# Two-layer graph network kernel: fusing the weight products that share a left operand into 512-column matmuls, with the PSUM layout, waits and TensorE order rearranged to suit

A Trainium2 kernel in raw Bass, reviewed for correctness before it was run.

## The reference

~~~python
import numpy as np
import jax
import jax.numpy as jnp
def _softmax(x, axis=-1):
    return jax.nn.softmax(x, axis=axis)
def _gelu(x):
    return jax.nn.gelu(x, approximate=True)
def _silu(x):
    return jax.nn.silu(x)
def _sigmoid(x):
    return jax.nn.sigmoid(x)
def _layernorm(x, axis=-1, eps=1e-05):
    m = jnp.mean(x, axis=axis, keepdims=True)
    v = jnp.var(x, axis=axis, keepdims=True)
    return (x - m) / jnp.sqrt(v + eps)
def _scatter_add(tgt, idx, src, axis=0):
    return tgt.at[idx].add(src)
def _segment_sum(src, seg, n):
    return jax.ops.segment_sum(src, seg, n)
kernel_name = 'mk_adj_resnorm_d2_adj_r2_fb0e44'
def setup_inputs(seed: int=0):
    np.random.seed(seed)
    _w = jnp.asarray
    def _rec_inputs():
        import jax
        import jax.numpy as jnp
        _gk = jax.random.key(seed)
        x = -0.0002928 + 1 * jax.random.normal(jax.random.fold_in(_gk, 1), (32, 256, 256), jnp.float32)
        _w = (1.0 + jnp.arange(256, dtype=jnp.float32)) ** (-0.5)
        _w = _w / _w.mean()
        _pij = jnp.clip(0.015625 * _w[:, None] * _w[None, :], 0.0, 1.0)
        _a = jax.random.uniform(jax.random.fold_in(_gk, 2), (32, 256, 256)) < _pij
        _a = jnp.logical_or(_a, jnp.swapaxes(_a, -1, -2))
        _a = jnp.logical_or(_a, jnp.eye(256, dtype=bool))
        _af = _a.astype(jnp.float32)
        _af = _af * jax.random.uniform(jax.random.fold_in(_gk, 3), (32, 256, 256), jnp.float32, 0.05, 1)
        adj = _af
        return (x, adj)
    x, adj = _rec_inputs()
    def _L0_gnn_setup():
        import jax, jax.numpy as jnp
        import numpy as np
        B, N, DIN, DOUT, K = (4, 1024, 256, 256, 3)
        key = jax.random.key(seed)
        ks = jax.random.split(key, 8)
        X = jax.random.normal(ks[0], (B, N, DIN), dtype=jnp.float32)
        A = jax.random.uniform(ks[1], (B, N, N), dtype=jnp.float32)
        Wv = jax.random.normal(ks[2], (DIN, DOUT), dtype=jnp.float32) * 0.02
        bv = jax.random.normal(ks[3], (DOUT,), dtype=jnp.float32) * 0.02
        aw = jax.random.normal(ks[4], (2 * DOUT, 1), dtype=jnp.float32) * 0.05
        ab = jax.random.normal(ks[5], (1,), dtype=jnp.float32) * 0.05
        Wk = jax.random.normal(ks[6], (K, DIN, DOUT), dtype=jnp.float32) * 0.02
        bk = jax.random.normal(ks[7], (K, DOUT), dtype=jnp.float32) * 0.02
        return {'X': X, 'A': A, 'Wv': Wv, 'bv': bv, 'aw': aw, 'ab': ab, 'Wk': Wk, 'bk': bk}
    _L0_gnn_all = _L0_gnn_setup()
    _L0_gnn_in = {k: v for k, v in _L0_gnn_all.items() if k in ('Wv', 'bv', 'aw', 'ab', 'Wk', 'bk')}
    del _L0_gnn_all
    def _L1_gnn_setup():
        import jax, jax.numpy as jnp
        import numpy as np
        EPS = 1e-06
        key = jax.random.key(seed)
        k1, k2, k3 = jax.random.split(key, 3)
        B, N, F, O = (8, 2048, 256, 256)
        x = jax.random.normal(k1, (B, N, F), dtype=jnp.float32)
        adj = jax.random.uniform(k2, (B, N, N), dtype=jnp.float32)
        W = jax.random.normal(k3, (O, 2 * F), dtype=jnp.float32) * (1.0 / np.sqrt(2 * F))
        return {'x': x, 'adj': adj, 'W': W}
    _L1_gnn_all = _L1_gnn_setup()
    _L1_gnn_in = {k: v for k, v in _L1_gnn_all.items() if k in ('W',)}
    del _L1_gnn_all
    return {'x': x, 'adj': adj, 'L0_gnn_Wv': _L0_gnn_in['Wv'], 'L0_gnn_bv': _L0_gnn_in['bv'], 'L0_gnn_aw': _L0_gnn_in['aw'], 'L0_gnn_ab': _L0_gnn_in['ab'], 'L0_gnn_Wk': _L0_gnn_in['Wk'], 'L0_gnn_bk': _L0_gnn_in['bk'], 'L1_gnn_W': _L1_gnn_in['W']}
def reference(x, adj, L0_gnn_Wv, L0_gnn_bv, L0_gnn_aw, L0_gnn_ab, L0_gnn_Wk, L0_gnn_bk, L1_gnn_W):
    import jax
    import jax.numpy as jnp
    def _L0_gnn_ref(X, A, Wv, bv, aw, ab, Wk, bk):
        import jax, jax.numpy as jnp
        import numpy as np
        B, N, DIN, DOUT, K = (4, 1024, 256, 256, 3)
        d = Wv.shape[1]
        Xw = X @ Wv + bv
        sj = Xw @ aw[:d, 0]
        si = Xw @ aw[d:, 0]
        e = jax.nn.leaky_relu(sj[:, None, :] + si[:, :, None] + ab[0], negative_slope=0.2)
        alpha_matrix = A * jnp.exp(e)
        transition = alpha_matrix / (jnp.sum(alpha_matrix, axis=-1, keepdims=True) + 1e-12)
        H = jnp.zeros(X.shape[:-1] + (d,), dtype=X.dtype)
        Xk = X
        for k in range(Wk.shape[0]):
            H = H + Xk @ Wk[k] + bk[k]
            Xk = jnp.einsum('bij,bjd->bid', transition, Xk)
        return jax.nn.relu(H)
    def _L1_gnn_ref(x, adj, W):
        import jax, jax.numpy as jnp
        import numpy as np
        EPS = 1e-06
        deg = jnp.sum(adj, axis=-1, keepdims=True)
        agg = jnp.einsum('bij,bjf->bif', adj, x) / jnp.maximum(deg, EPS)
        cat = jnp.concatenate([x, agg], axis=2)
        out = jnp.einsum('bnf,of->bno', cat, W)
        return jax.nn.relu(out)
    x = _layernorm(x + _L0_gnn_ref(x, adj, L0_gnn_Wv, L0_gnn_bv, L0_gnn_aw, L0_gnn_ab, L0_gnn_Wk, L0_gnn_bk), axis=-1)
    x = _layernorm(x + _L1_gnn_ref(x, adj, L1_gnn_W), axis=-1)
    return x
_drawn_inputs = setup_inputs
def setup_inputs(seed=0):
    import zlib
    import numpy as np
    out = dict(_drawn_inputs(seed))
    spreads = {}
    factors = {'L0_gnn_Wv': 3.249, 'L0_gnn_bv': 8.0, 'L0_gnn_aw': 3.373}
    for name, (base, spread) in spreads.items():
        noise = np.random.default_rng([zlib.crc32(name.encode()), seed]).standard_normal(out[name].shape)
        drawn = base * np.exp(spread * noise) if base else spread * noise
        out[name] = jnp.asarray(drawn.astype(out[name].dtype))
    for name, factor in factors.items():
        out[name] = (out[name] * factor).astype(out[name].dtype)
    return out
~~~

## The kernel before

This version passed the check below.

~~~python
import concourse.bass as bass
from concourse import mybir
from contextlib import ExitStack
def build(nc, x_in, adj_in, wv_in, bv_in, aw_in, ab_in, wk_in, bk_in, w1_in, out):
    f32, f32r = mybir.dt.float32, mybir.dt.float32r
    ALU, ACT, AX = mybir.AluOpType, mybir.ActivationFunctionType, mybir.AxisListType
    GRAPHS, N, D = x_in.shape
    P = 128
    NB = N // P
    DB = D // P
    LN_EPS, SUM_EPS, DEG_EPS, SLOPE = 1e-5, 1e-12, 1e-6, 0.2
    COLS = 4
    SJ, SI, SI_SLOPED = 0, 1, 2
    XSLOTS = 4
    UNROLL = 4
    FIRST_LOOPED = 2
    LOOPED = (GRAPHS - 2 - FIRST_LOOPED) // UNROLL * UNROLL
    BEFORE = list(range(-2, FIRST_LOOPED))
    AFTER = list(range(FIRST_LOOPED + LOOPED, GRAPHS + 2))
    x_rows = x_in.rearrange("g (b p) d -> g p b d", p=P)
    adj_rows = adj_in.rearrange("g (b p) d -> g p b d", p=P)
    out_rows = out.rearrange("g (b p) d -> g p b d", p=P)
    def here(base, c):
        return not isinstance(base, int) or 0 <= c < GRAPHS
    def done(base, c):
        return base + (c + 1)
    def landed(base, c, slots):
        return base * (16 // slots) + 16 * (c // slots + 1)
    ctx = ExitStack()
    with ctx:
        def sb(name, shape, dt=f32):
            return ctx.enter_context(nc.sbuf_tensor(name, shape, dt))
        def sem(name):
            return ctx.enter_context(nc.semaphore(name))
        x = sb("x", [P, XSLOTS, NB, D])
        adj = sb("adj", [P, 2, NB, N])
        xt_hi, xt_lo = sb("xt_hi", [P, 4, DB, N], f32r), sb("xt_lo", [P, 4, DB, N], f32r)
        u_hi, u_lo = sb("u_hi", [P, 2, NB, D], f32r), sb("u_lo", [P, 2, NB, D], f32r)
        v_hi, v_lo = sb("v_hi", [P, NB, D], f32r), sb("v_lo", [P, NB, D], f32r)
        tt_hi, tt_lo = sb("tt_hi", [P, NB, N], f32r), sb("tt_lo", [P, NB, N], f32r)
        bt_hi, bt_lo = sb("bt_hi", [P, 2, NB, N], f32r), sb("bt_lo", [P, 2, NB, N], f32r)
        x1t_hi, x1t_lo = sb("x1t_hi", [P, DB, N], f32r), sb("x1t_lo", [P, DB, N], f32r)
        g_hi, g_lo = sb("g_hi", [P, NB, D], f32r), sb("g_lo", [P, NB, D], f32r)
        steep, gentle = sb("steep", [P, NB, N]), sb("gentle", [P, NB, N])
        trans = sb("trans", [P, NB, N])
        badj = sb("badj", [P, NB, N])
        y1 = sb("y1", [P, NB, D])
        x1 = sb("x1", [P, 2, NB, D])
        y2 = sb("y2", [P, NB, D])
        res = sb("res", [P, 2, NB, D])
        scores = sb("scores", [P, NB, COLS])
        row_sum, row_inv = sb("row_sum", [P, NB]), sb("row_inv", [P, NB])
        deg, deg_inv = sb("deg", [P, NB]), sb("deg_inv", [P, NB])
        deg_scratch = sb("deg_scratch", [P, NB, N])
        bn1, bn2 = sb("bn1", [P, NB, 6]), sb("bn2", [P, NB, 6])
        mv1, mv2 = sb("mv1", [P, NB, 2]), sb("mv2", [P, NB, 2])
        ln_var, ln_rstd, ln_shift = (sb(f"ln_{name}", [P, 2, NB]) for name in ("var", "rstd", "shift"))
        w2_hi, w2_lo = sb("w2_hi", [P, DB, D + COLS], f32r), sb("w2_lo", [P, DB, D + COLS], f32r)
        w1_hi, w1_lo = sb("w1_hi", [P, DB, D], f32r), sb("w1_lo", [P, DB, D], f32r)
        w0_hi, w0_lo = sb("w0_hi", [P, DB, D], f32r), sb("w0_lo", [P, DB, D], f32r)
        wx_hi, wx_lo = sb("wx_hi", [P, DB, D], f32r), sb("wx_lo", [P, DB, D], f32r)
        wa_hi, wa_lo = sb("wa_hi", [P, DB, D], f32r), sb("wa_lo", [P, DB, D], f32r)
        wk = sb("wk", [P, 3, DB, D])
        wv = sb("wv", [P, DB, D])
        wcat = sb("wcat", [P, D // P, 2 * D])
        aw = sb("aw", [P, 2, D])
        bv, ab, bk = sb("bv", [P, D]), sb("ab", [P, 1]), sb("bk", [P, 3, D])
        bias01, bias = sb("bias01", [P, D]), sb("bias", [P, D])
        w2s = sb("w2s", [P, DB, COLS])
        score_scratch = sb("score_scratch", [P, 6, D])
        const_parts, score_const = sb("const_parts", [P, 3]), sb("score_const", [P, COLS])
        minus_half, minus_one, ln_eps = sb("minus_half", [P, NB]), sb("minus_one", [P, NB]), sb("ln_eps", [P, NB])
        ident = sb("ident", [P, P])
        def bank(name, shape):
            return ctx.enter_context(nc.psum_tensor(name, shape, f32))
        u_ps = bank("u_ps", [P, 2, 512])
        v_ps = bank("v_ps", [P, NB, D])
        h_ps = bank("h_ps", [P, NB, D])
        g_ps = bank("g_ps", [P, NB, D])
        o_ps = bank("o_ps", [P, NB, D])
        ta_ps = bank("ta_ps", [P, 2, 256])
        tb_ps = bank("tb_ps", [P, 2, 256])
        sj_ps = u_ps[:, :, 384:512]
        s_x = [sem(f"s_x{i}") for i in range(XSLOTS)]
        s_adj = [sem(f"s_adj{i}") for i in range(2)]
        s_res = [sem(f"s_res{i}") for i in range(2)]
        s_wk = [sem(f"s_wk{i}") for i in range(3)]
        s_wcat, s_wv, s_const_in, s_bk = sem("s_wcat"), sem("s_wv"), sem("s_const_in"), sem("s_bk")
        s_ident0, s_ident, s_half = sem("s_ident0"), sem("s_ident"), sem("s_half")
        s_wt = sem("s_wt")
        s_whi, s_wlo = sem("s_whi"), sem("s_wlo")
        W2, W2_COLS, W1, W0, WX, WA = range(1, 7)
        s_cols, s_parts, s_const = sem("s_cols"), sem("s_parts"), sem("s_const")
        s_bias01, s_bias = sem("s_bias01"), sem("s_bias")
        p_xt, p_u, p_sj, p_tt, p_bt = sem("p_xt"), sem("p_u"), sem("p_sj"), sem("p_tt"), sem("p_bt")
        p_v, p_h, p_x1t, p_g, p_o = sem("p_v"), sem("p_h"), sem("p_x1t"), sem("p_g"), sem("p_o")
        a_xt, a_u, a_tt, a_bt = sem("a_xt"), sem("a_u"), sem("a_tt"), sem("a_bt")
        a_v, a_x1t, a_g, a_exp, a_deg = sem("a_v"), sem("a_x1t"), sem("a_g"), sem("a_exp"), sem("a_deg")
        v_xt, v_u, v_tt, v_bt = sem("v_xt"), sem("v_u"), sem("v_tt"), sem("v_bt")
        v_v, v_x1t, v_g = sem("v_v"), sem("v_x1t"), sem("v_g")
        v_degc, v_deg = sem("v_degc"), sem("v_deg")
        v_alpha, v_sum, v_inv, v_exp = sem("v_alpha"), sem("v_sum"), sem("v_inv"), sem("v_exp")
        v_hb, v_y1, v_mv1 = sem("v_hb"), sem("v_y1"), sem("v_mv1")
        v_y2, v_mv2 = sem("v_y2"), sem("v_mv2")
        g_t, g_badj, g_x1, g_res = sem("g_t"), sem("g_badj"), sem("g_x1"), sem("g_res")
        block = ctx.enter_context(nc.Block())
        @block.sync
        def _(sp):
            def load_x(base, c):
                if not here(base, c):
                    return
                if here(base, c - XSLOTS):
                    sp.wait_ge(v_y1, done(base, c - XSLOTS))
                sp.dma_start(x[:, c % XSLOTS], x_rows[base + c]).then_inc(s_x[c % XSLOTS], 16)
            def load_adj(base, c):
                if not here(base, c):
                    return
                if here(base, c - 2):
                    sp.wait_ge(v_alpha, done(base, c - 2))
                    sp.wait_ge(g_badj, done(base, c - 2))
                sp.dma_start(adj[:, c % 2], adj_rows[base + c]).then_inc(s_adj[c % 2], 16)
            def store(base, c):
                if here(base, c):
                    sp.wait_ge(g_res, done(base, c))
                    sp.dma_start(out_rows[base + c], res[:, c % 2]).then_inc(s_res[c % 2], 16)
            def iteration(base, k):
                load_x(base, k + 2)
                load_adj(base, k + 2)
                store(base, k - 2)
            def load_wk(i):
                sp.dma_start(wk[:, i], wk_in[i].rearrange("(b p) d -> p b d", p=P)).then_inc(s_wk[i], 16)
            load_x(0, 0)
            load_wk(2)
            load_adj(0, 0)
            load_x(0, 1)
            load_wk(1)
            sp.dma_start(wcat[:], w1_in.rearrange("(b p) f -> p b f", p=P)).then_inc(s_wcat, 16)
            load_wk(0)
            load_adj(0, 1)
            for k in BEFORE[2:]:
                iteration(0, k)
            with sp.Fori(0, LOOPED // UNROLL) as group:
                for k in range(FIRST_LOOPED, FIRST_LOOPED + UNROLL):
                    iteration(group * UNROLL, k)
            for k in AFTER:
                iteration(0, k)
            for slot in range(2):
                sp.wait_ge(s_res[slot], landed(0, GRAPHS - 2 + slot, 2))
        @block.gpsimd
        def _(gp):
            nc.gpsimd.memset(ident[:], 0.0).then_inc(s_ident0, 1)
            nc.gpsimd.memset(minus_half[:], -0.5).then_inc(s_half, 1)
            nc.gpsimd.memset(minus_one[:], -1.0).then_inc(s_half, 1)
            nc.gpsimd.memset(ln_eps[:], LN_EPS).then_inc(s_half, 1)
            gp.wait_ge(s_ident0, 1)
            nc.gpsimd.affine_select(out=ident[:], in_=ident[:], compare_op=ALU.not_equal, fill=1.0, base=0,
                                    pattern=[[-1, P]], channel_multiplier=1).then_inc(s_ident, 1)
            gp.wait_ge(s_half, 3)
            def normalise(layer, mv, src, dst, finished):
                nc.gpsimd.tensor_tensor(ln_var[:, layer], mv[:, :, 1], ln_eps[:], ALU.add)
                nc.gpsimd.tensor_tensor(ln_shift[:, layer], mv[:, :, 0], minus_one[:], ALU.mult)
                gp.drain()
                nc.gpsimd.tensor_tensor(ln_rstd[:, layer], ln_var[:, layer], minus_half[:], ALU.pow)
                gp.drain()
                nc.gpsimd.tensor_tensor(ln_shift[:, layer], ln_shift[:, layer], ln_rstd[:, layer], ALU.mult)
                gp.drain()
                for b in range(NB):
                    last = nc.gpsimd.tensor_scalar(dst[:, b], src[:, b], ln_rstd[:, layer, b:b + 1], ln_shift[:, layer, b:b + 1],
                                                   ALU.mult, ALU.add)
                last.then_inc(finished, 1)
            def iteration(base, k):
                if here(base, k + 1):
                    gp.wait_ge(v_deg, done(base, k + 1))
                    if here(base, k):
                        gp.wait_ge(p_bt, done(base, k))
                    nc.gpsimd.tensor_tensor(badj[:], adj[:, (k + 1) % 2],
                                            deg_inv[:, :, None].broadcast_to([P, NB, N]), ALU.mult).then_inc(g_badj, 1)
                if here(base, k - 2):
                    gp.wait_ge(v_mv2, done(base, k - 2))
                    if here(base, k - 4):
                        gp.wait_ge(s_res[k % 2], landed(base, k - 4, 2))
                    normalise(1, mv2, y2[:], res[:, k % 2], g_res)
                if here(base, k + 1):
                    gp.wait_ge(v_inv, done(base, k + 1))
                    nc.gpsimd.tensor_tensor(trans[:], trans[:], row_inv[:, :, None].broadcast_to([P, NB, N]),
                                            ALU.mult).then_inc(g_t, 1)
                if here(base, k):
                    gp.wait_ge(v_mv1, done(base, k))
                    normalise(0, mv1, y1[:], x1[:, k % 2], g_x1)
            for k in BEFORE:
                iteration(0, k)
            with gp.Fori(0, LOOPED // UNROLL) as group:
                for k in range(FIRST_LOOPED, FIRST_LOOPED + UNROLL):
                    iteration(group * UNROLL, k)
            for k in AFTER:
                iteration(0, k)
        @block.scalar
        def _(act):
            def high(dst, src, finished):
                nc.scalar.activation(dst, src, ACT.Copy).then_inc(finished, 1)
            act.dma_start(wv[:], wv_in.rearrange("(b p) d -> p b d", p=P)).then_inc(s_wv, 16)
            act.dma_start(aw[:], aw_in.rearrange("(h d) one -> one h d", d=D).broadcast_to([P, 2, D])).then_inc(s_wv, 16)
            act.dma_start(bv[:], bv_in.rearrange("(one d) -> one d", one=1).broadcast_to([P, D])).then_inc(s_const_in, 16)
            act.dma_start(ab[:], ab_in.rearrange("(one d) -> one d", one=1).broadcast_to([P, 1])).then_inc(s_const_in, 16)
            act.dma_start(bk[:], bk_in.rearrange("(one k) d -> one k d", one=1).broadcast_to([P, 3, D])).then_inc(s_bk, 16)
            def exponentials(base, c):
                act.wait_ge(p_sj, done(base, c))
                for b in range(NB):
                    nc.scalar.activation(steep[:, b].rearrange("p (j q) -> p j q", q=P), sj_ps, ACT.Exp,
                                         bias=scores[:, b, SI:SI + 1])
                    last = nc.scalar.activation(gentle[:, b].rearrange("p (j q) -> p j q", q=P), sj_ps, ACT.Exp,
                                                bias=scores[:, b, SI_SLOPED:SI_SLOPED + 1], scale=SLOPE)
                last.then_inc(a_exp, 1)
            def degrees(base, c):
                if here(base, c):
                    act.wait_ge(s_adj[c % 2], landed(base, c, 2))
                    for b in range(NB):
                        last = nc.scalar.activation(deg_scratch[:, b], adj[:, c % 2, b], ACT.Copy,
                                                    accum_out=deg[:, b:b + 1])
                    last.then_inc(a_deg, 1)
            def iteration(base, k):
                if here(base, k):
                    act.wait_ge(p_bt, done(base, k))
                    high(bt_hi[:, k % 2], ta_ps[:], a_bt)
                    act.wait_ge(p_tt, done(base, k))
                    high(tt_hi[:], tb_ps[:], a_tt)
                if here(base, k + 1):
                    act.wait_ge(p_u, done(base, k + 1))
                    high(u_hi[:, (k + 1) % 2], u_ps[:, :, 0:D], a_u)
                if here(base, k - 1):
                    act.wait_ge(p_x1t, done(base, k - 1))
                    high(x1t_hi[:], ta_ps[:], a_x1t)
                if here(base, k):
                    act.wait_ge(p_v, done(base, k))
                    high(v_hi[:], v_ps[:], a_v)
                if here(base, k + 2):
                    act.wait_ge(p_xt, done(base, k + 2))
                    high(xt_hi[:, (k + 2) % 4], tb_ps[:], a_xt)
                if here(base, k + 1):
                    exponentials(base, k + 1)
                if here(base, k - 1):
                    act.wait_ge(p_g, done(base, k - 1))
                    high(g_hi[:], g_ps[:], a_g)
                degrees(base, k + 2)
            act.wait_ge(s_wk[2], 16)
            high(w2_hi[:, :, 0:D], wk[:, 2], s_whi)
            act.wait_ge(p_xt, done(0, 0))
            high(xt_hi[:, 0], tb_ps[:], a_xt)
            act.wait_ge(s_cols, 1)
            high(w2_hi[:, :, D:D + COLS], w2s[:], s_whi)
            degrees(0, 0)
            act.wait_ge(s_wk[1], 16)
            high(w1_hi[:], wk[:, 1], s_whi)
            act.wait_ge(p_u, done(0, 0))
            high(u_hi[:, 0], u_ps[:, :, 0:D], a_u)
            act.wait_ge(p_xt, done(0, 1))
            high(xt_hi[:, 1], tb_ps[:], a_xt)
            exponentials(0, 0)
            act.wait_ge(s_wk[0], 16)
            high(w0_hi[:], wk[:, 0], s_whi)
            act.wait_ge(s_wt, 1)
            high(wx_hi[:], v_ps[:], s_whi)
            high(wa_hi[:], h_ps[:], s_whi)
            act.wait_ge(v_deg, done(0, 0))
            degrees(0, 1)
            for k in BEFORE[2:]:
                iteration(0, k)
            with act.Fori(0, LOOPED // UNROLL) as group:
                for k in range(FIRST_LOOPED, FIRST_LOOPED + UNROLL):
                    iteration(group * UNROLL, k)
            for k in AFTER:
                iteration(0, k)
        @block.vector
        def _(dve):
            def low(dst, src, hi, finished):
                nc.vector.tensor_tensor(dst, src, hi.bitcast(f32), ALU.subtract).then_inc(finished, 1)
            nc.vector.memset(w2s[:], 0.0).then_inc(s_parts, 1)
            nc.vector.memset(score_const[:], 0.0).then_inc(s_parts, 1)
            dve.wait_ge(s_parts, 2)
            dve.wait_ge(s_wv, 16 * 2)
            for b in range(DB):
                for col in (SJ, SI):
                    nc.vector.scalar_tensor_tensor(score_scratch[:, 2 * b + col], wv[:, b], 1.0, aw[:, col], ALU.mult,
                                                   ALU.mult, accum_out=w2s[:, b, col:col + 1]).then_inc(s_parts, 1)
            dve.wait_ge(s_parts, 2 + 4)
            nc.vector.tensor_scalar(w2s[:, :, SI_SLOPED], w2s[:, :, SI], SLOPE, None, ALU.mult).then_inc(s_cols, 1)
            def score_constant():
                dve.wait_ge(s_const_in, 16 * 2)
                for col in (SJ, SI):
                    nc.vector.scalar_tensor_tensor(score_scratch[:, 4 + col], bv[:], 1.0, aw[:, col], ALU.mult,
                                                   ALU.mult, accum_out=const_parts[:, col:col + 1]).then_inc(s_parts, 1)
                dve.wait_ge(s_parts, 2 + 6)
                nc.vector.scalar_tensor_tensor(score_const[:, SI:SI + 1], const_parts[:, 0:1], ab[:],
                                               const_parts[:, 1:2], ALU.add, ALU.add).then_inc(s_const, 1)
                dve.wait_ge(s_const, 1)
                nc.vector.tensor_scalar(score_const[:, SI_SLOPED:SI_SLOPED + 1], score_const[:, SI:SI + 1], SLOPE,
                                        None, ALU.mult).then_inc(s_const, 1)
                dve.wait_ge(s_const, 2)
            def summed_biases():
                dve.wait_ge(s_bk, 16)
                nc.vector.tensor_tensor(bias01[:], bk[:, 0], bk[:, 1], ALU.add).then_inc(s_bias01, 1)
                dve.wait_ge(s_bias01, 1)
                nc.vector.tensor_tensor(bias[:], bias01[:], bk[:, 2], ALU.add).then_inc(s_bias, 1)
                dve.wait_ge(s_bias, 1)
            def degrees(base, c):
                if here(base, c):
                    if here(base, c - 1):
                        dve.wait_ge(g_badj, done(base, c - 1))
                    dve.wait_ge(a_deg, done(base, c))
                    nc.vector.tensor_scalar(deg_inv[:], deg[:], DEG_EPS, None, ALU.max).then_inc(v_degc, 1)
                    dve.wait_ge(v_degc, done(base, c))
                    nc.vector.reciprocal(deg_inv[:], deg_inv[:]).then_inc(v_deg, 1)
            def split_u(base, c):
                if here(base, c):
                    dve.wait_ge(a_u, done(base, c))
                    nc.vector.tensor_tensor(scores[:], u_ps[:, :, D:D + COLS],
                                            score_const[:, None, :].broadcast_to([P, NB, COLS]), ALU.add)
                    low(u_lo[:, c % 2], u_ps[:, :, 0:D], u_hi[:, c % 2], v_u)
            def split_xt(base, c):
                if here(base, c):
                    dve.wait_ge(a_xt, done(base, c))
                    low(xt_lo[:, c % 4], tb_ps[:], xt_hi[:, c % 4], v_xt)
            def edge_weights(base, c):
                if here(base, c):
                    dve.wait_ge(a_exp, done(base, c))
                    nc.vector.tensor_tensor(steep[:], steep[:], gentle[:], ALU.max).then_inc(v_exp, 1)
                    dve.wait_ge(v_exp, done(base, c))
                    for b in range(NB):
                        last = nc.vector.scalar_tensor_tensor(trans[:, b], adj[:, c % 2, b], 1.0, steep[:, b],
                                                              ALU.mult, ALU.mult, accum_out=row_sum[:, b:b + 1])
                    last.then_inc(v_alpha, 1)
                    dve.wait_ge(v_alpha, done(base, c))
                    nc.vector.tensor_scalar(row_inv[:], row_sum[:], SUM_EPS, None, ALU.add).then_inc(v_sum, 1)
                    dve.wait_ge(v_sum, done(base, c))
                    nc.vector.reciprocal(row_inv[:], row_inv[:]).then_inc(v_inv, 1)
            def statistics(base, c, y, written, bn, mv, finished):
                dve.wait_ge(written, done(base, c))
                for b in range(NB):
                    nc.vector.bn_stats(bn[:, b], y[:, b])
                dve.drain()
                for b in range(NB):
                    last = nc.vector.bn_aggr(mv[:, b], bn[:, b])
                last.then_inc(finished, 1)
            def iteration(base, k):
                degrees(base, k + 1)
                if here(base, k):
                    dve.wait_ge(a_bt, done(base, k))
                    low(bt_lo[:, k % 2], ta_ps[:], bt_hi[:, k % 2], v_bt)
                    dve.wait_ge(a_tt, done(base, k))
                    low(tt_lo[:], tb_ps[:], tt_hi[:], v_tt)
                if here(base, k - 2):
                    dve.wait_ge(p_o, done(base, k - 2))
                    if here(base, k - 3):
                        dve.wait_ge(g_res, done(base, k - 3))
                    nc.vector.scalar_tensor_tensor(y2[:], o_ps[:], 0.0, x1[:, (k - 2) % 2], ALU.max,
                                                   ALU.add).then_inc(v_y2, 1)
                    statistics(base, k - 2, y2[:], v_y2, bn2[:], mv2[:], v_mv2)
                split_u(base, k + 1)
                if here(base, k - 1):
                    dve.wait_ge(a_x1t, done(base, k - 1))
                    low(x1t_lo[:], ta_ps[:], x1t_hi[:], v_x1t)
                if here(base, k):
                    dve.wait_ge(a_v, done(base, k))
                    low(v_lo[:], v_ps[:], v_hi[:], v_v)
                split_xt(base, k + 2)
                if here(base, k - 1):
                    dve.wait_ge(a_g, done(base, k - 1))
                    low(g_lo[:], g_ps[:], g_hi[:], v_g)
                edge_weights(base, k + 1)
                if here(base, k):
                    dve.wait_ge(p_h, done(base, k))
                    nc.vector.tensor_tensor(y1[:], h_ps[:], bias[:, None, :].broadcast_to([P, NB, D]),
                                            ALU.add).then_inc(v_hb, 1)
                    dve.wait_ge(v_hb, done(base, k))
                    nc.vector.scalar_tensor_tensor(y1[:], y1[:], 0.0, x[:, k % XSLOTS], ALU.max,
                                                   ALU.add).then_inc(v_y1, 1)
                    statistics(base, k, y1[:], v_y1, bn1[:], mv1[:], v_mv1)
            dve.wait_ge(s_whi, W2)
            low(w2_lo[:, :, 0:D], wk[:, 2], w2_hi[:, :, 0:D], s_wlo)
            split_xt(0, 0)
            dve.wait_ge(s_whi, W2_COLS)
            low(w2_lo[:, :, D:D + COLS], w2s[:], w2_hi[:, :, D:D + COLS], s_wlo)
            score_constant()
            degrees(0, 0)
            dve.wait_ge(s_whi, W1)
            low(w1_lo[:], wk[:, 1], w1_hi[:], s_wlo)
            split_u(0, 0)
            split_xt(0, 1)
            edge_weights(0, 0)
            dve.wait_ge(s_whi, W0)
            low(w0_lo[:], wk[:, 0], w0_hi[:], s_wlo)
            dve.wait_ge(s_whi, WA)
            low(wx_lo[:], v_ps[:], wx_hi[:], s_wlo)
            low(wa_lo[:], h_ps[:], wa_hi[:], s_wlo)
            summed_biases()
            for k in BEFORE[2:]:
                iteration(0, k)
            with dve.Fori(0, LOOPED // UNROLL) as group:
                for k in range(FIRST_LOOPED, FIRST_LOOPED + UNROLL):
                    iteration(group * UNROLL, k)
            for k in AFTER:
                iteration(0, k)
        @block.tensor
        def _(pe):
            def product(dst, left, right, b, first):
                left_hi, left_lo = left
                right_hi, right_lo = right
                rows = slice(b * P, (b + 1) * P)
                for lh, rh in ((left_hi, right_lo), (left_lo, right_hi), (left_hi, right_hi)):
                    for kb in range(2):
                        last = nc.tensor.matmul(dst, lh[:, kb, rows], rh[:, kb], start=first, stop=True,
                                                skip_group_check=True)
                        first = False
                return last
            def transposed(dst, src):
                for c in range(2):
                    for r in range(2):
                        last = nc.tensor.transpose(dst[:, c, r * P:(r + 1) * P], src[:, r, c * P:(c + 1) * P],
                                                   ident[:])
                return last
            def transpose_x(base, c):
                if here(base, c):
                    pe.wait_ge(s_x[c % XSLOTS], landed(base, c, XSLOTS))
                    transposed(tb_ps, x[:, c % XSLOTS]).then_inc(p_xt, 1)
            def iteration(base, k):
                xt = [(xt_hi[:, (k + i) % 4], xt_lo[:, (k + i) % 4]) for i in range(2)]
                u = (u_hi[:, k % 2], u_lo[:, k % 2])
                if here(base, k):
                    for b in range(NB):
                        product(v_ps[:, b], xt[0], (w1_hi, w1_lo), b, b == 0)
                if here(base, k + 1):
                    pe.wait_ge(v_xt, done(base, k + 1))
                    for b in range(NB):
                        last = product(u_ps[:, b, 0:D + COLS], xt[1], (w2_hi, w2_lo), b, True)
                    last.then_inc(p_u, 1)
                if here(base, k - 1):
                    pe.wait_ge(g_x1, done(base, k - 1))
                    if here(base, k):
                        pe.wait_ge(v_bt, done(base, k))
                    transposed(ta_ps, x1[:, (k - 1) % 2]).then_inc(p_x1t, 1)
                if here(base, k):
                    pe.wait_ge(v_tt, done(base, k))
                    for b in range(NB):
                        last = product(v_ps[:, b], (tt_hi, tt_lo), u, b, False)
                    last.then_inc(p_v, 1)
                transpose_x(base, k + 2)
                if here(base, k + 1):
                    pe.wait_ge(v_u, done(base, k + 1))
                    for b in range(NB):
                        last = nc.tensor.transpose(sj_ps[:, b], scores[:, b, SJ:SJ + 1].broadcast_to([P, P]), ident[:])
                    last.then_inc(p_sj, 1)
                if k == -1:
                    pe.wait_ge(s_wcat, 16)
                    transposed(v_ps, wcat[:, :, 0:D])
                    transposed(h_ps, wcat[:, :, D:2 * D]).then_inc(s_wt, 1)
                if here(base, k - 1):
                    pe.wait_ge(v_x1t, done(base, k - 1))
                    for b in range(NB):
                        last = product(g_ps[:, b], (x1t_hi, x1t_lo), (wa_hi, wa_lo), b, b == 0)
                    last.then_inc(p_g, 1)
                if here(base, k):
                    for b in range(NB):
                        product(h_ps[:, b], xt[0], (w0_hi, w0_lo), b, b == 0)
                    pe.wait_ge(v_v, done(base, k))
                    for b in range(NB):
                        last = product(h_ps[:, b], (tt_hi, tt_lo), (v_hi, v_lo), b, False)
                    last.then_inc(p_h, 1)
                if here(base, k - 1):
                    if here(base, k - 2):
                        pe.wait_ge(v_y2, done(base, k - 2))
                    for b in range(NB):
                        product(o_ps[:, b], (x1t_hi, x1t_lo), (wx_hi, wx_lo), b, b == 0)
                    pe.wait_ge(v_g, done(base, k - 1))
                    for b in range(NB):
                        last = product(o_ps[:, b], (bt_hi[:, (k - 1) % 2], bt_lo[:, (k - 1) % 2]), (g_hi, g_lo), b, False)
                    last.then_inc(p_o, 1)
                if here(base, k + 1):
                    pe.wait_ge(g_badj, done(base, k + 1))
                    transposed(ta_ps, badj).then_inc(p_bt, 1)
                    pe.wait_ge(g_t, done(base, k + 1))
                    if here(base, k + 2):
                        pe.wait_ge(v_xt, done(base, k + 2))
                    transposed(tb_ps, trans).then_inc(p_tt, 1)
            pe.wait_ge(s_ident, 1)
            transpose_x(0, 0)
            pe.wait_ge(s_wlo, W2_COLS)
            for k in BEFORE[1:]:
                if k == 0:
                    pe.wait_ge(s_wlo, WA)
                iteration(0, k)
            with pe.Fori(0, LOOPED // UNROLL) as group:
                for k in range(FIRST_LOOPED, FIRST_LOOPED + UNROLL):
                    iteration(group * UNROLL, k)
            for k in AFTER:
                iteration(0, k)
_INS = ["x", "adj", "L0_gnn_Wv", "L0_gnn_bv", "L0_gnn_aw", "L0_gnn_ab", "L0_gnn_Wk", "L0_gnn_bk", "L1_gnn_W"]
def kernel(**inputs):
    import numpy as np
    import concourse.bacc as bacc
    from concourse.bass_utils import run_bass_kernel_spmd
    nc = bacc.Bacc("TRN2", target_bir_lowering=False, num_devices=1)
    arrays, args = {}, []
    for name in _INS:
        a = np.ascontiguousarray(inputs[name])
        arrays[f"in_{name}"] = a
        args.append(nc.dram_tensor(f"in_{name}", a.shape, mybir.dt.from_np(a.dtype), kind="ExternalInput").ap())
    out = nc.dram_tensor("result", arrays["in_x"].shape, mybir.dt.float32, kind="ExternalOutput").ap()
    build(nc, *args, out)
    r = run_bass_kernel_spmd(nc, [arrays], core_ids=[0])
    return r.results[0]["result"]
~~~

## The change

The change halves the number of matmuls that multiply `xt` by W1 and W0 and `x1t` by Wa and Wx. It places W1 beside W0 (`w10`) and Wa beside Wx (`wax`), so one 512-column product fills both halves of a PSUM bank. `v`/`h` and `g`/`o` become column halves of `vh_ps` and `go_ps`, and the later products accumulate into their half. A wait on `v_hb` is added and the wait on `v_y2` moves, each ahead of its fused product, and the `badj` transposes are issued earlier so that TensorE has work before it needs `g_lo`.

~~~diff
--- before.py
+++ after.py
@@ -55,12 +55,10 @@
         bn1, bn2 = sb("bn1", [P, NB, 6]), sb("bn2", [P, NB, 6])
         mv1, mv2 = sb("mv1", [P, NB, 2]), sb("mv2", [P, NB, 2])
         ln_var, ln_rstd, ln_shift = (sb(f"ln_{name}", [P, 2, NB]) for name in ("var", "rstd", "shift"))
         w2_hi, w2_lo = sb("w2_hi", [P, DB, D + COLS], f32r), sb("w2_lo", [P, DB, D + COLS], f32r)
-        w1_hi, w1_lo = sb("w1_hi", [P, DB, D], f32r), sb("w1_lo", [P, DB, D], f32r)
-        w0_hi, w0_lo = sb("w0_hi", [P, DB, D], f32r), sb("w0_lo", [P, DB, D], f32r)
-        wx_hi, wx_lo = sb("wx_hi", [P, DB, D], f32r), sb("wx_lo", [P, DB, D], f32r)
-        wa_hi, wa_lo = sb("wa_hi", [P, DB, D], f32r), sb("wa_lo", [P, DB, D], f32r)
+        w10_hi, w10_lo = sb("w10_hi", [P, DB, 2 * D], f32r), sb("w10_lo", [P, DB, 2 * D], f32r)
+        wax_hi, wax_lo = sb("wax_hi", [P, DB, 2 * D], f32r), sb("wax_lo", [P, DB, 2 * D], f32r)
         wk = sb("wk", [P, 3, DB, D])
         wv = sb("wv", [P, DB, D])
         wcat = sb("wcat", [P, D // P, 2 * D])
         aw = sb("aw", [P, 2, D])
@@ -73,15 +71,15 @@
         ident = sb("ident", [P, P])
         def bank(name, shape):
             return ctx.enter_context(nc.psum_tensor(name, shape, f32))
         u_ps = bank("u_ps", [P, 2, 512])
-        v_ps = bank("v_ps", [P, NB, D])
-        h_ps = bank("h_ps", [P, NB, D])
-        g_ps = bank("g_ps", [P, NB, D])
-        o_ps = bank("o_ps", [P, NB, D])
+        vh_ps = bank("vh_ps", [P, 2, 512])
+        go_ps = bank("go_ps", [P, 2, 512])
         ta_ps = bank("ta_ps", [P, 2, 256])
         tb_ps = bank("tb_ps", [P, 2, 256])
         sj_ps = u_ps[:, :, 384:512]
+        v_ps, h_ps = vh_ps[:, :, 0:D], vh_ps[:, :, D:2 * D]
+        g_ps, o_ps = go_ps[:, :, 0:D], go_ps[:, :, D:2 * D]
         s_x = [sem(f"s_x{i}") for i in range(XSLOTS)]
         s_adj = [sem(f"s_adj{i}") for i in range(2)]
         s_res = [sem(f"s_res{i}") for i in range(2)]
         s_wk = [sem(f"s_wk{i}") for i in range(3)]
@@ -231,17 +229,17 @@
                     act.wait_ge(p_x1t, done(base, k - 1))
                     high(x1t_hi[:], ta_ps[:], a_x1t)
                 if here(base, k):
                     act.wait_ge(p_v, done(base, k))
-                    high(v_hi[:], v_ps[:], a_v)
+                    high(v_hi[:], v_ps, a_v)
                 if here(base, k + 2):
                     act.wait_ge(p_xt, done(base, k + 2))
                     high(xt_hi[:, (k + 2) % 4], tb_ps[:], a_xt)
                 if here(base, k + 1):
                     exponentials(base, k + 1)
                 if here(base, k - 1):
                     act.wait_ge(p_g, done(base, k - 1))
-                    high(g_hi[:], g_ps[:], a_g)
+                    high(g_hi[:], g_ps, a_g)
                 degrees(base, k + 2)
             act.wait_ge(s_wk[2], 16)
             high(w2_hi[:, :, 0:D], wk[:, 2], s_whi)
             act.wait_ge(p_xt, done(0, 0))
@@ -249,19 +247,19 @@
             act.wait_ge(s_cols, 1)
             high(w2_hi[:, :, D:D + COLS], w2s[:], s_whi)
             degrees(0, 0)
             act.wait_ge(s_wk[1], 16)
-            high(w1_hi[:], wk[:, 1], s_whi)
+            high(w10_hi[:, :, 0:D], wk[:, 1], s_whi)
             act.wait_ge(p_u, done(0, 0))
             high(u_hi[:, 0], u_ps[:, :, 0:D], a_u)
             act.wait_ge(p_xt, done(0, 1))
             high(xt_hi[:, 1], tb_ps[:], a_xt)
             exponentials(0, 0)
             act.wait_ge(s_wk[0], 16)
-            high(w0_hi[:], wk[:, 0], s_whi)
+            high(w10_hi[:, :, D:2 * D], wk[:, 0], s_whi)
             act.wait_ge(s_wt, 1)
-            high(wx_hi[:], v_ps[:], s_whi)
-            high(wa_hi[:], h_ps[:], s_whi)
+            high(wax_hi[:, :, D:2 * D], v_ps, s_whi)
+            high(wax_hi[:, :, 0:D], h_ps, s_whi)
             act.wait_ge(v_deg, done(0, 0))
             degrees(0, 1)
             for k in BEFORE[2:]:
                 iteration(0, k)
@@ -351,26 +349,26 @@
                 if here(base, k - 2):
                     dve.wait_ge(p_o, done(base, k - 2))
                     if here(base, k - 3):
                         dve.wait_ge(g_res, done(base, k - 3))
-                    nc.vector.scalar_tensor_tensor(y2[:], o_ps[:], 0.0, x1[:, (k - 2) % 2], ALU.max,
+                    nc.vector.scalar_tensor_tensor(y2[:], o_ps, 0.0, x1[:, (k - 2) % 2], ALU.max,
                                                    ALU.add).then_inc(v_y2, 1)
                     statistics(base, k - 2, y2[:], v_y2, bn2[:], mv2[:], v_mv2)
                 split_u(base, k + 1)
                 if here(base, k - 1):
                     dve.wait_ge(a_x1t, done(base, k - 1))
                     low(x1t_lo[:], ta_ps[:], x1t_hi[:], v_x1t)
                 if here(base, k):
                     dve.wait_ge(a_v, done(base, k))
-                    low(v_lo[:], v_ps[:], v_hi[:], v_v)
+                    low(v_lo[:], v_ps, v_hi[:], v_v)
                 split_xt(base, k + 2)
                 if here(base, k - 1):
                     dve.wait_ge(a_g, done(base, k - 1))
-                    low(g_lo[:], g_ps[:], g_hi[:], v_g)
+                    low(g_lo[:], g_ps, g_hi[:], v_g)
                 edge_weights(base, k + 1)
                 if here(base, k):
                     dve.wait_ge(p_h, done(base, k))
-                    nc.vector.tensor_tensor(y1[:], h_ps[:], bias[:, None, :].broadcast_to([P, NB, D]),
+                    nc.vector.tensor_tensor(y1[:], h_ps, bias[:, None, :].broadcast_to([P, NB, D]),
                                             ALU.add).then_inc(v_hb, 1)
                     dve.wait_ge(v_hb, done(base, k))
                     nc.vector.scalar_tensor_tensor(y1[:], y1[:], 0.0, x[:, k % XSLOTS], ALU.max,
                                                    ALU.add).then_inc(v_y1, 1)
@@ -382,17 +380,17 @@
             low(w2_lo[:, :, D:D + COLS], w2s[:], w2_hi[:, :, D:D + COLS], s_wlo)
             score_constant()
             degrees(0, 0)
             dve.wait_ge(s_whi, W1)
-            low(w1_lo[:], wk[:, 1], w1_hi[:], s_wlo)
+            low(w10_lo[:, :, 0:D], wk[:, 1], w10_hi[:, :, 0:D], s_wlo)
             split_u(0, 0)
             split_xt(0, 1)
             edge_weights(0, 0)
             dve.wait_ge(s_whi, W0)
-            low(w0_lo[:], wk[:, 0], w0_hi[:], s_wlo)
+            low(w10_lo[:, :, D:2 * D], wk[:, 0], w10_hi[:, :, D:2 * D], s_wlo)
             dve.wait_ge(s_whi, WA)
-            low(wx_lo[:], v_ps[:], wx_hi[:], s_wlo)
-            low(wa_lo[:], h_ps[:], wa_hi[:], s_wlo)
+            low(wax_lo[:, :, D:2 * D], v_ps, wax_hi[:, :, D:2 * D], s_wlo)
+            low(wax_lo[:, :, 0:D], h_ps, wax_hi[:, :, 0:D], s_wlo)
             summed_biases()
             for k in BEFORE[2:]:
                 iteration(0, k)
             with dve.Fori(0, LOOPED // UNROLL) as group:
@@ -425,10 +423,12 @@
             def iteration(base, k):
                 xt = [(xt_hi[:, (k + i) % 4], xt_lo[:, (k + i) % 4]) for i in range(2)]
                 u = (u_hi[:, k % 2], u_lo[:, k % 2])
                 if here(base, k):
-                    for b in range(NB):
-                        product(v_ps[:, b], xt[0], (w1_hi, w1_lo), b, b == 0)
+                    if here(base, k - 1):
+                        pe.wait_ge(v_hb, done(base, k - 1))
+                    for b in range(NB):
+                        product(vh_ps[:, b], xt[0], (w10_hi, w10_lo), b, True)
                 if here(base, k + 1):
                     pe.wait_ge(v_xt, done(base, k + 1))
                     for b in range(NB):
                         last = product(u_ps[:, b, 0:D + COLS], xt[1], (w2_hi, w2_lo), b, True)
@@ -453,31 +453,28 @@
                     pe.wait_ge(s_wcat, 16)
                     transposed(v_ps, wcat[:, :, 0:D])
                     transposed(h_ps, wcat[:, :, D:2 * D]).then_inc(s_wt, 1)
                 if here(base, k - 1):
+                    if here(base, k - 2):
+                        pe.wait_ge(v_y2, done(base, k - 2))
                     pe.wait_ge(v_x1t, done(base, k - 1))
                     for b in range(NB):
-                        last = product(g_ps[:, b], (x1t_hi, x1t_lo), (wa_hi, wa_lo), b, b == 0)
+                        last = product(go_ps[:, b], (x1t_hi, x1t_lo), (wax_hi, wax_lo), b, True)
                     last.then_inc(p_g, 1)
                 if here(base, k):
-                    for b in range(NB):
-                        product(h_ps[:, b], xt[0], (w0_hi, w0_lo), b, b == 0)
                     pe.wait_ge(v_v, done(base, k))
                     for b in range(NB):
                         last = product(h_ps[:, b], (tt_hi, tt_lo), (v_hi, v_lo), b, False)
                     last.then_inc(p_h, 1)
-                if here(base, k - 1):
-                    if here(base, k - 2):
-                        pe.wait_ge(v_y2, done(base, k - 2))
-                    for b in range(NB):
-                        product(o_ps[:, b], (x1t_hi, x1t_lo), (wx_hi, wx_lo), b, b == 0)
+                if here(base, k + 1):
+                    pe.wait_ge(g_badj, done(base, k + 1))
+                    transposed(ta_ps, badj).then_inc(p_bt, 1)
+                if here(base, k - 1):
                     pe.wait_ge(v_g, done(base, k - 1))
                     for b in range(NB):
                         last = product(o_ps[:, b], (bt_hi[:, (k - 1) % 2], bt_lo[:, (k - 1) % 2]), (g_hi, g_lo), b, False)
                     last.then_inc(p_o, 1)
                 if here(base, k + 1):
-                    pe.wait_ge(g_badj, done(base, k + 1))
-                    transposed(ta_ps, badj).then_inc(p_bt, 1)
                     pe.wait_ge(g_t, done(base, k + 1))
                     if here(base, k + 2):
                         pe.wait_ge(v_xt, done(base, k + 2))
                     transposed(tb_ps, trans).then_inc(p_tt, 1)
~~~

## The check

The check is the build for the chip, then a run in the instruction-level simulator with its race detector on. The run must end, and the outputs must be finite and agree with the reference within bounds. The ways it can end:

A. it passes
B. a data race: two accesses to the same memory (SBUF, PSUM or DRAM) that nothing orders, a PSUM bank conflict among them
C. a semaphore race: a wait that different increments can meet, or an increment or clear that is not ordered with a wait and can change what the wait sees
D. deadlock or hang: instructions wait on each other for ever, whether the build finds the cycle, the simulator stops, or the run times out
E. NaN or inf turns up in an output or on the way
F. wrong values: finite, but they differ from the reference by more than the check allows
G. a read of memory that was never written or still holds another tile's data, or an access out of bounds
H. the build refuses the kernel: no space, an operand or instruction that the hardware rules do not allow, or a check of the builder such as low-precision accumulation
I. the chip stops the program with an error

## The review, before the run

**Least trusted place: the new position of `transposed(ta_ps, badj).then_inc(p_bt, 1)`.** In iteration k it transposes graph k+1. It used to follow the `o_ps` product of graph k-1 and now precedes it.

That product reads `bt_hi[:, (k - 1) % 2]` and `bt_lo[:, (k - 1) % 2]`. The next writer of that slot is ScalarE in its iteration k+1: `act.wait_ge(p_bt, done(base, k))` and then `high(bt_hi[:, k % 2], ta_ps[:], a_bt)`. The slot is (k+1) % 2, which equals (k-1) % 2.

Before the change, `p_bt` for graph k+1 implied that the product of graph k-1 had finished, because TensorE completes in order. Now `p_bt` fires first.

Numbers: in TensorE iteration 1, the transposes of graph 2 raise `p_bt` to 3, and then the `o` product of graph 0 reads slot 0. ScalarE iteration 2 waits for `p_bt >= 3` and writes `bt_hi` slot 0.

Search for another edge from that product to that write:
- ScalarE's waits in iteration k are `p_bt`, `p_tt`, `p_u`, `p_x1t`, `p_v`, `p_xt`, `p_sj`, `p_g` and `s_adj`. All of these come from work placed before the `o` product of k-1.
- The adjacency load behind `s_adj` waits for `v_alpha` and `g_badj` of graph k, which also come earlier.
- `v_g` points the wrong way: it lets the product start and says nothing of its end.
- VectorE writes `bt_lo` after `a_bt` of k+1, and that write comes before its `dve.wait_ge(p_o, ...)` for graph k-1 in the same iteration. `bt_lo` has the same hole.

The timing overlaps too. ScalarE may write as soon as `p_bt` fires, and TensorE starts 24 matmuls on the slot at that same point if `v_g` is already in. This is a write after a read with nothing to order it, on every graph from 2 on.

**Bank sharing in `vh_ps`.** One bank holds v and h of one block.
- ScalarE and VectorE read `v_ps` between `p_v` and `v_v`. TensorE adds the later product (`tt` by `v`) to h only after `pe.wait_ge(v_v, ...)`.
- VectorE reads `h_ps` between `p_h` and `v_hb`. The next fused product waits for `v_hb` of k-1. Safe.

**Bank sharing in `go_ps`.** g is read between `p_g` and `v_g`, and the `o` product waits for `v_g`. o is read up to `v_y2`, and the fused product waits for `v_y2` of k-2. Safe.

**Accumulation flags.** Each block now has its own bank, and `first=True` on its first 512-column matmul sets the written bits of both halves. The later `first=False` products add to one half, and nothing clears the bank between. The Trainium skill's PSUM page says such a clear covers the whole 2 KiB bank, and this layout respects that.

**Setup.** The `wcat` transposes fill both halves and raise `s_wt`. ScalarE reads v into Wx (`D:2D`) and h into Wa (`0:D`), matching g first and o second. TensorE waits `s_wlo >= WA` before k = 0, so both halves are read before reuse. The `s_whi` and `s_wlo` counts and order are unchanged at 6.

**`ta_ps` reuse.** The moved transposes still follow the wait on `v_x1t` of k-1. For k = 0 they follow `v_tt` of graph 0, which VectorE raises after it has read `ta_ps` for `bt_lo`. Safe.

**Deadlock.** `g_badj` of k+1 needs `v_deg` of k+1 and `p_bt` of k, and neither needs the `o` product of k-1. `v_hb` of k-1 needs `p_h` of k-1 and the edge weights of graph k, whose `p_sj` is already issued. `v_y2` of k-2 needs `p_o` from the iteration before. No cycle.

**Space and shapes.** PSUM is 2+2+2+1+1 = 8 banks, as before. SBUF is unchanged. A 512-column fp32 output is exactly one bank.

**Numerics.** The same three-term split products are summed.

Chances: A 4%, B 91%, C 1%, D 1%, E 0%, F 2%, G 0%, H 1%, I 0%.

Forecast: B.

## The result

The version failed with a data race.

~~~text
RaceCondition: Single-core race (core 0)
WRITE(bt_hi) without proper synchronization with prior op READ(bt_hi) which is PE instruction #179, but this WRITE is only synchronized with PE instructions through #174.
Prior Instruction I-1284 :  PE Matmult out=[dt.float32@go_ps_set+256:[[1024, 128], [1, 256]]] in=[dt.float32r@g_hi_set:[[512, 128], [1, 256]], dt.float32r@bt_hi_set:[[1024, 128], [1, 128]]] start_tensor_calc=False stop_tensor_calc=True tile_size=(128, 128) tile_position=(0, 0) 
Current Instruction I-492 : ACT Activation wait:S[p_bt]>=R[Activation_tmp_489] out=[dt.float32r@bt_hi_set:[[1024, 128], [1, 512]]] in=[dt.float32@ta_ps_set:[[512, 128], [1, 512]], 0, 1, 0] func=ActivationFunctionType.Copy  update:S[a_bt]++1
~~~

## The repair

A later version passed the same check. Against the failing version:

~~~diff
--- before.py
+++ after.py
@@ -38,7 +38,7 @@
         u_hi, u_lo = sb("u_hi", [P, 2, NB, D], f32r), sb("u_lo", [P, 2, NB, D], f32r)
         v_hi, v_lo = sb("v_hi", [P, NB, D], f32r), sb("v_lo", [P, NB, D], f32r)
         tt_hi, tt_lo = sb("tt_hi", [P, NB, N], f32r), sb("tt_lo", [P, NB, N], f32r)
-        bt_hi, bt_lo = sb("bt_hi", [P, 2, NB, N], f32r), sb("bt_lo", [P, 2, NB, N], f32r)
+        bt_hi, bt_lo = sb("bt_hi", [P, 4, NB, N], f32r), sb("bt_lo", [P, 4, NB, N], f32r)
         x1t_hi, x1t_lo = sb("x1t_hi", [P, DB, N], f32r), sb("x1t_lo", [P, DB, N], f32r)
         g_hi, g_lo = sb("g_hi", [P, NB, D], f32r), sb("g_lo", [P, NB, D], f32r)
         steep, gentle = sb("steep", [P, NB, N]), sb("gentle", [P, NB, N])
@@ -219,7 +219,7 @@
             def iteration(base, k):
                 if here(base, k):
                     act.wait_ge(p_bt, done(base, k))
-                    high(bt_hi[:, k % 2], ta_ps[:], a_bt)
+                    high(bt_hi[:, k % 4], ta_ps[:], a_bt)
                     act.wait_ge(p_tt, done(base, k))
                     high(tt_hi[:], tb_ps[:], a_tt)
                 if here(base, k + 1):
@@ -343,7 +343,7 @@
                 degrees(base, k + 1)
                 if here(base, k):
                     dve.wait_ge(a_bt, done(base, k))
-                    low(bt_lo[:, k % 2], ta_ps[:], bt_hi[:, k % 2], v_bt)
+                    low(bt_lo[:, k % 4], ta_ps[:], bt_hi[:, k % 4], v_bt)
                     dve.wait_ge(a_tt, done(base, k))
                     low(tt_lo[:], tb_ps[:], tt_hi[:], v_tt)
                 if here(base, k - 2):
@@ -471,7 +471,7 @@
                 if here(base, k - 1):
                     pe.wait_ge(v_g, done(base, k - 1))
                     for b in range(NB):
-                        last = product(o_ps[:, b], (bt_hi[:, (k - 1) % 2], bt_lo[:, (k - 1) % 2]), (g_hi, g_lo), b, False)
+                        last = product(o_ps[:, b], (bt_hi[:, (k - 1) % 4], bt_lo[:, (k - 1) % 4]), (g_hi, g_lo), b, False)
                     last.then_inc(p_o, 1)
                 if here(base, k + 1):
                     pe.wait_ge(g_t, done(base, k + 1))
~~~

## Which parts matter

Each of these was run through the same check:

- only the part of the repair at lines 222 to 222 (from `high(bt_hi[:, k % 2], ta_ps[:], a_bt)`) of the failing version: was refused by the build ("IndexError: index 2 for dimension 1 is out of range [0, 2) for [128, 2, 2, 256]. Note bass does not support negative indexing. /   line 505, in kernel: build(nc, *args, out) /   line 195, in build: @block.scalar")
- only the part of the repair at lines 346 to 346 (from `low(bt_lo[:, k % 2], ta_ps[:], bt_hi[:, k % 2], v_bt)`) of the failing version: was refused by the build ("IndexError: index 2 for dimension 1 is out of range [0, 2) for [128, 2, 2, 256]. Note bass does not support negative indexing. /   line 505, in kernel: build(nc, *args, out) /   line 271, in build: @block.vector")
- only the part of the repair at lines 474 to 474 (from `last = product(o_ps[:, b], (bt_hi[:, (k - 1) % 2], bt_lo[:, (k - 1) % `) of the failing version: was refused by the build ("IndexError: index 2 for dimension 1 is out of range [0, 2) for [128, 2, 2, 256]. Note bass does not support negative indexing. /   line 505, in kernel: build(nc, *args, out) /   line 401, in build: @block.tensor")
- the repair without its part at lines 41 to 41 (from `bt_hi, bt_lo = sb("bt_hi", [P, 2, NB, N], f32r), sb("bt_lo", [P, 2, NB`) of the failing version: was refused by the build ("IndexError: index 2 for dimension 1 is out of range [0, 2) for [128, 2, 2, 256]. Note bass does not support negative indexing. /   line 505, in kernel: build(nc, *args, out) /   line 195, in build: @block.scalar")
- the repair without its part at lines 346 to 346 (from `low(bt_lo[:, k % 2], ta_ps[:], bt_hi[:, k % 2], v_bt)`) of the failing version: failed with a data race ("RaceCondition: Single-core race (core 0) / WRITE(bt_lo) without proper synchronization with prior op READ(bt_lo) which is PE instruction #177, but this WRITE is only synchronized with PE instructions through #174. / Prior Instruction I-1282 :  PE Matmult out=[dt.float32@go_ps_set+256:[[1024, 128], [1, 256]]] in=[dt.float32r@g_hi_set:[[512, 128], [1, 256]], dt.float32r@bt_lo_set:[[2048, 128], [1, 128]]] start_tensor_calc=False stop_tensor_calc=True tile_size=(128, 128) tile_position=(0, 0) ")
- only the part of the repair at lines 41 to 41 (from `bt_hi, bt_lo = sb("bt_hi", [P, 2, NB, N], f32r), sb("bt_lo", [P, 2, NB`) of the failing version: failed with a data race, as before

## Why

**The lines.** The change moved `transposed(ta_ps, badj).then_inc(p_bt, 1)` ahead of the product that reads `(bt_hi[:, (k - 1) % 2], bt_lo[:, (k - 1) % 2])`. ScalarE guards its write of `bt_hi` by `p_bt` alone: `act.wait_ge(p_bt, done(base, k))`, then `high(bt_hi[:, k % 2], ta_ps[:], a_bt)`.

In TensorE iteration k the transposes are for graph k+1 and the product is for graph k-1. With two slots these share a slot. Before the change the product came first in TensorE's order, so `p_bt` for graph k+1 also announced that the reader of the old slot was done. Afterwards it announces the transposes and the work before them, and the product is no longer among that work.

**The count.** TensorE matmuls and transposes can be numbered from 1, leaving waits out.
- The first `transpose_x` gives 4.
- Iteration -1 adds 12 + 4 + 2 + 8 + 4 + 4, which reaches 38.
- Iteration 0 adds 12 + 12 + 12 + 4 + 2 + 12 + 4 + 4, which reaches 100.
- Iteration 1 adds 12 + 12 + 4 + 12 + 4 + 2 + 12 + 12, which reaches 170. The four `badj` transposes of graph 2 end at 174.

The `o_ps` product of graph 0 starts at 175. Its fifth matmul is `left_hi` with `right_hi`, `kb` 0, block 0, which is #179. The printed operands agree: `g_hi_set` and `bt_hi_set` with no offset, into `go_ps_set+256`.

ScalarE's write is for graph 2, slot 0, in its first looped trip, where the wait value sits in a register. `p_bt` reaches 3 at #174, so the write is ordered only "through #174". No other wait on ScalarE's path covers #179. In particular `act.wait_ge(p_tt, done(base, k))` would imply the product has finished, but it comes after the write.

**The repair.** Four slots put the previous user of the slot at graph k-4. Its product runs in TensorE iteration k-3. `p_bt` for graph k is raised in iteration k-1, so it lies behind that read in TensorE's order. The missing edge now exists, so this is a cure and the early transposes stay. `bt_lo` inherits the order through `a_bt`.

**The parts.**
- The widened allocation alone still races as before, because the indices still use two slots.
- Each of the three index lines alone, and the repair without the allocation, are refused with an `IndexError`. Those runs show that the index needs the space and nothing about ordering.
- Without line 346 the race moves to `bt_lo`, PE instruction #177, again "through #174". That is the third matmul of the same product, so `bt_lo` had the same hole.
- The repair without line 222 and the repair without line 474 were not run. By reading, writer and reader must use the same modulus.

The shared banks, the fused weights, the added `v_hb` wait and the moved `v_y2` wait all stay in the passing version and none of them touches `bt_hi` or `bt_lo`, so they are not the cause. The early transposes stay as well; they raced in combination with the two slots.

**Not settled.** Three slots would be ordered by the same argument (reader in iteration k-2), but 3 does not divide `UNROLL = 4`, so the static slot index would not match across loop trips; not run. Waiting for `p_tt` of graph k, or for `p_o` of graph k-2, before the write would also supply the edge; not run.

## On a chip

It could do harm: ScalarE and VectorE could put the transposed adjacency of graph k+1 into a slot that TensorE is still reading for graph k-1, giving wrong sums. This rests on the code, where no semaphore separates the two, and on the Trainium skill's page "Trainium Architecture — The Big Picture", which calls unsynchronised concurrent access to one memory a real hazard. Whether the two overlap in time on a chip is not shown.

## The review in hindsight

The review was right in letter, buffer and mechanism. The deciding step was to ask what `p_bt` had implied besides its own transposes: "Before the change, `p_bt` for graph k+1 implied that the product of graph k-1 had finished, because TensorE completes in order. Now `p_bt` fires first." It then searched ScalarE's other waits for a replacement edge and found none. Its example of graph 2 writing slot 0 against the product of graph 0 is the very pair that the tool reported, and its remark on `bt_lo` was borne out by the run without line 346.

One number is wrong. The review says "TensorE starts 24 matmuls on the slot", but `product` issues three pairs times two `kb`, or 6 matmuls, and NB is 2, so there are 12. The conclusion does not depend on it.

## What to carry to other kernels

When an increment is moved earlier in an engine's instruction stream, list everything the old position implied to its waiters, including reads of buffers the increment does not name. For each rotating buffer, work out in which iteration the last reader of the slot runs and in which iteration the writer's semaphore is raised; check that the reader comes first in the order in which that engine completes its work, or that another wait orders the write after it. If the early signal is wanted, one repair is to deepen the rotation: check the new depth by the same count and against the unroll factor, and change the allocation and every writer's and reader's index together, since leaving VectorE's write of `bt_lo` at the old modulus raced again here.
